# A change to a kernel

A Trainium2 kernel in Tile for eight cores. Each change is traced through the code before it is run; then its result is given, and at the end why.

## The inputs

From the reference program:

~~~python
kernel_name = 'mk_conv_preact_d2_conv_nchw64_ce596e'
_drawn_inputs = setup_float32
def setup_float32(seed: int = 0):
    np.random.seed(seed)
    _w = jnp.asarray
    def _rec_inputs():
        import jax
        import jax.numpy as jnp
        _gk = jax.random.key(0)
        x = 1.508e-05 + 1 * jax.random.normal(jax.random.fold_in(_gk, 1), (16, 64, 256, 256), jnp.float32)
        return x
    x = _rec_inputs()
    def _L0_conv_setup():
        import jax, jax.numpy as jnp
        import numpy as np
        from jax import lax
        EPS = 1e-08
        def _depthwise_sobel(x):
            c = x.shape[1]
            kx = jnp.array([[-1.0, 0.0, 1.0], [-2.0, 0.0, 2.0], [-1.0, 0.0, 1.0]], dtype=x.dtype)
            ky = jnp.array([[1.0, 2.0, 1.0], [0.0, 0.0, 0.0], [-1.0, -2.0, -1.0]], dtype=x.dtype)
            wx = jnp.tile(kx[None, None], (c, 1, 1, 1))
            wy = jnp.tile(ky[None, None], (c, 1, 1, 1))
            dn = lax.conv_dimension_numbers(x.shape, wx.shape, ('NCHW', 'OIHW', 'NCHW'))
            gx = lax.conv_general_dilated(x, wx, window_strides=(1, 1), padding='SAME', dimension_numbers=dn, feature_group_count=c)
            gy = lax.conv_general_dilated(x, wy, window_strides=(1, 1), padding='SAME', dimension_numbers=dn, feature_group_count=c)
            return jnp.sqrt(gx * gx + gy * gy + EPS)
        key = jax.random.key(0)
        x = jax.random.normal(key, (16, 64, 256, 256), dtype=jnp.float32)
        return {'x': x}
    _L0_conv_all = _L0_conv_setup()
    _L0_conv_in = {k: v for k, v in _L0_conv_all.items() if k in ()}
    del _L0_conv_all
    def _L1_conv_setup():
        import jax, jax.numpy as jnp
        import numpy as np
        NC = 64
        B, H, W = (32, 128, 128)
        key = jax.random.key(0)
        kx, = jax.random.split(key, 1)
        x = jax.random.normal(kx, (B, NC, H, W), dtype=jnp.float32)
        exp_param = jnp.eye(NC, dtype=jnp.float32)[:, :, None, None]
        bias = jnp.zeros((NC, 1, 1), dtype=jnp.float32)
        return {'x': x, 'exp_param': exp_param, 'bias': bias}
    _L1_conv_all = _L1_conv_setup()
    _L1_conv_in = {k: v for k, v in _L1_conv_all.items() if k in ('exp_param', 'bias', )}
    del _L1_conv_all
    return {
        "x": x,
        "L1_conv_exp_param": _L1_conv_in["exp_param"],
        "L1_conv_bias": _L1_conv_in["bias"],
    }
def setup_float32(seed=0):
    import zlib
    import numpy as np
    out = dict(_drawn_inputs(seed))
    spreads = {'L1_conv_bias': (0.0, 0.419)}
    factors = {}
    for name, (base, spread) in spreads.items():
        noise = np.random.default_rng([zlib.crc32(name.encode()), seed]).standard_normal(out[name].shape)
        drawn = base * np.exp(spread * noise) if base else spread * noise
        out[name] = jnp.asarray(drawn.astype(out[name].dtype))
    for name, factor in factors.items():
        out[name] = (out[name] * factor).astype(out[name].dtype)
    return out
def setup_inputs():
    return {k: jnp.asarray(v).astype(jnp.bfloat16) for k, v in setup_float32(0).items()}
~~~

## The kernel

This version passes the check below.

~~~python
import contextlib
import math
import numpy as np
import concourse.bass as bass
import concourse.tile as tile
from concourse import mybir
from concourse.libnrt import get_dma_mask_from_physical, logical_to_physical_core_id
BF = mybir.dt.bfloat16
F32 = mybir.dt.float32
AF = mybir.ActivationFunctionType
ALU = mybir.AluOpType
NB = 16
C = 64
W = 256
RPC = 32
HR = 16
WP = W + 2
NPX = HR * W
CH = 1024
NCH = NPX // CH
ND = 6
NG = 8
NP = 4
NX = 4
DEPTH = 3
CREDIT = 4.0
SLACK = 0.1
GROUPS = [list(range(8))]
def input_shard_spec():
    return {}
def _tables():
    ident = np.eye(128, dtype=np.float32)
    ch = np.arange(128) % C
    grp = (ch[:, None] // 2 == ch[None, :] // 2).astype(np.float32) / 32.0
    flags = np.ones((8, 128, 2), dtype=np.float32)
    flags[0, :64, 0] = 0.0
    flags[7, 64:, 1] = 0.0
    return ident, grp, flags
def _credit_signals():
    table = [()] * 128
    for base in range(0, 128, 8):
        zero = logical_to_physical_core_id(base, 0)
        to = []
        for q in range(1, 8):
            one = logical_to_physical_core_id(base + q, 0)
            mask = get_dma_mask_from_physical(zero, one)
            engines = [e for e in range(16) if mask >> e & 1]
            to.append((one, engines[q % len(engines)]))
        table[zero] = tuple(to)
    return tuple(table)
COST = dict(
    conv=("PE", 2.36, "p", None), square=("ACT", 0.92, "sq", "p"), add=("DVE", 0.34, None, "sq"),
    stats1=("DVE", 0.6, None, None), mag_ln=("ACT", 1.13, "ls", None), mag_exp=("ACT", 0.95, None, "ls"),
    x1=("DVE", 0.6, None, None), stats2=("DVE", 0.6, None, None), aggr1=("DVE", 0.12, None, None), pack1=("DVE", 0.13, None, None),
    aggr2=("DVE", 0.12, None, None), pack2=("DVE", 0.13, None, None), exch1=("POOL", 0.1, None, None), exch2=("POOL", 0.1, None, None),
    tot1=("PE", 0.15, "sm", None), sum1=("DVE", 0.1, None, "sm"), pads=("DVE", 0.13, None, None), cols=("DVE", 0.15, None, None),
    var1=("DVE", 0.13, None, None), fix0=("DVE", 0.26, None, None), fix17=("DVE", 0.26, None, None), edge=("DVE", 0.34, None, None),
    eps1=("DVE", 0.07, None, None), inv1=("DVE", 0.07, None, None),
    d=("POOL", 3.5, None, None), load=("POOL", 2.0, None, None), **{"pass": ("POOL", 0.4, None, None)}, tot2=("PE", 0.15, "sm", None),
    sum2=("DVE", 0.1, None, "sm"), var2=("DVE", 0.13, None, None), scales=("ACT", 0.55, None, None), shift=("DVE", 0.1, None, None),
    y=("DVE", 0.46, "y", None), bias=("DVE", 0.4, None, None), ln=("ACT", 1.04, None, None),
    mm=("PE", 0.53, "p", None), exp=("ACT", 0.93, None, "p"), o=("DVE", 0.6, None, "y"), send=("POOL", 0.4, None, None),
)
BUFS = dict(p=3, sq=3, ls=1, sm=2, y=2)
BIAS = {"aggr2": 5, "bias": -2, "var2": 5, "square": 25, "ln": 5, "shift": -20, "mag_ln": 0, "conv": -1, "o": -13, "x1": -17, "cols": -1, "pack2": 10, "exp": 7, "mag_exp": 4, "tot1": 20, "load": -17, "pack1": -14, "scales": -18, "eps1": 23, "var1": 2, "inv1": -6, "sum2": 24, "fix17": -16, "y": 21, "d": -6, "pads": 28, "add": 0, "exch1": 2, "aggr1": 0, "mm": 18, "exch2": 15, "fix0": 21, "stats1": -6, "sum1": -4, "edge": -15, "stats2": -10, "tot2": -6}
URGENT = {}
HOP = 0.13
GATHER = 7.0
EARLY = 3.0
FLIGHT = 6.5
STORE = 5.85
FINE, PAIRS, WIDE = {0: 2, 2: 2, 4: 2, 6: 1, 7: 1}, {0: 2, 2: 2, 4: 2, 6: 2}, {0: 4, 4: 2, 6: 2}
S_PARTS = [FINE, FINE] + [WIDE] * (NB - 3) + [FINE]
HALF, WHOLE = {0: 1, 1: 1, 2: 1, 3: 1}, {0: 2, 2: 2}
B_PARTS = [HALF] * 2 + [WHOLE] * (NB - 3) + [HALF]
def _x1_parts(i):
    parts = {}
    for k, n in S_PARTS[i].items():
        for a in range(k, k + n, 2):
            parts[a] = (k, min(2, k + n - a))
    return parts
def _cost(key):
    name, i = key[:2]
    cost = COST[name][1]
    if name in ("mag_ln", "mag_exp"):
        cost += 0.43 * (S_PARTS[i][key[2]] - 2)
    if name == "ln":
        cost += 0.86 * (B_PARTS[i][key[2]] - 1)
    if name == "x1" and _x1_parts(i)[key[2]][1] == 1:
        cost -= 0.27
    return cost
def _graph():
    deps = {}
    def op(key, *after):
        deps[key] = [one if isinstance(one[-1], float) else (one, HOP) for one in after if one]
    for k in range(2, 8):
        op(("stats1", 1, k))
    for i in range(NB):
        head = [("cols", i), ("edge", i)] if i else []
        for k in range(8):
            op(("conv", i, k), *head, ("d", i, k // 4) if i else None)
            op(("square", i, k), ("conv", i, k))
            op(("add", i, k), ("square", i, k))
            if i + 2 < NB:
                op(("stats1", i + 2, k), (("pass", i + 2), 4.0) if i + 2 >= NX else (("load", i + 2), 9.0) if i + 2 > 2 else None)
        for k, n in S_PARTS[i].items():
            op(("mag_ln", i, k), *(("add", i, a) for a in range(k, k + n)), ("inv1", i) if i else None)
            op(("mag_exp", i, k), ("mag_ln", i, k))
        for a, (k, n) in _x1_parts(i).items():
            op(("x1", i, a), ("mag_exp", i, k))
            for b in range(a, a + n):
                op(("stats2", i, b), ("x1", i, a))
        for q, n in B_PARTS[i].items():
            op(("ln", i, q), *(("y", i, p) for p in range(q, q + n)))
            for p in range(q, q + n):
                op(("mm", i, p), ("ln", i, q))
        for q in range(4):
            op(("y", i, q), ("shift", i), ("y", i, q - 1) if q % 2 else None)
            op(("bias", i, q), ("y", i, q), ("stats2", i, 2 * q), ("stats2", i, 2 * q + 1))
            op(("exp", i, q), ("mm", i, q))
            op(("o", i, q), ("exp", i, q), ("bias", i, q))
        op(("aggr2", i), *(("stats2", i, k) for k in range(8)))
        op(("pack2", i), ("aggr2", i))
        op(("exch2", i), ("pack2", i))
        op(("tot2", i), (("exch2", i), GATHER if i else EARLY))
        op(("sum2", i), ("tot2", i))
        op(("var2", i), ("sum2", i))
        op(("scales", i), ("var2", i))
        op(("shift", i), ("scales", i))
        if i:
            op(("aggr1", i), *(("stats1", i, k) for k in range(2 if i == 1 else 0, 8)))
            op(("pack1", i), ("aggr1", i))
            op(("exch1", i), ("pack1", i))
            op(("tot1", i), (("exch1", i), GATHER if i > 2 else EARLY))
            op(("sum1", i), ("tot1", i))
            op(("pads", i), ("sum1", i))
            op(("cols", i), ("sum1", i), ("aggr1", i))
            op(("fix0", i), ("pads", i))
            op(("fix17", i), ("pads", i))
            op(("edge", i), ("fix0", i), ("fix17", i), ("conv", i - 2, 7) if i > 1 else None)
            op(("var1", i), ("sum1", i))
            op(("eps1", i), ("var1", i))
            op(("inv1", i), ("eps1", i))
            for h in range(2):
                there = (("pass", i), 4.0) if i >= NX else (("load", i), 9.0) if i > 2 else None
                op(("d", i, h), there, ("conv", i - 2, 4 * h + 3) if i > 1 else None)
        if NX <= i + 3 < NB:
            op(("pass", i + 3), (("load", i + 3), 8.0))
        if i + 3 < NB:
            op(("load", i + 3), *((("x1", i - 1, a) for a in _x1_parts(i - 1)) if i else ()), ("conv", i - 1, 7) if i else None)
        for c in range(NCH):
            op(("send", i, c), ("o", i, c))
    return deps
def _order():
    deps = _graph()
    after = {key: [] for key in deps}
    for key, before in deps.items():
        for one, lag in before:
            after[one].append((key, lag))
    due = {}
    def latest(key):
        if key not in due:
            t = STORE * (NCH * key[1] + key[2]) if key[0] == "send" else 1e6
            for one, lag in after[key]:
                t = min(t, latest(one) - lag - _cost(key))
            due[key] = t
        return due[key]
    for key in sorted(deps, key=lambda one: -one[1]):
        latest(key)
    end, free = {}, dict.fromkeys(("PE", "ACT", "DVE", "POOL"), 0.0)
    taken = {name: [] for name in BUFS}
    holder, stored, order, gone, halves = {}, [], [], 0.0, {}
    gives = dict(square=("conv", "p"), add=("square", "sq"), mag_exp=("mag_ln", "ls"), sum1=("tot1", "sm"),
                 sum2=("tot2", "sm"), exp=("mm", "p"), o=("y", "y"))
    waiting = {key: len(before) for key, before in deps.items()}
    ready = {key for key, n in waiting.items() if n == 0}
    def start(key):
        name = key[0]
        engine, _, take, _ = COST[name]
        t = free[engine]
        for one, lag in deps[key]:
            t = max(t, end[one] + lag)
        if name == "y" and key[2] % 2:
            take = None
        if take is not None and len(taken[take]) >= BUFS[take]:
            back = taken[take][-BUFS[take]]
            if back is None:
                return None
            t = max(t, back + HOP)
        if name == "add" and key[2] == 0 and key[1] >= 4:
            n = NCH * (key[1] - 4) + NCH - 1
            if len(stored) <= n:
                return None
            t = max(t, stored[n] + 2.0)
        if name == "send":
            n = NCH * key[1] + key[2]
            if len(stored) < n:
                return None
            t = max(t, gone)
            if n >= ND:
                t = max(t, stored[n - ND] + CREDIT)
        return t
    while ready:
        options = [(t, key) for key in ready if (t := start(key)) is not None]
        first = {}
        for t, key in options:
            engine = COST[key[0]][0]
            first[engine] = min(first.get(engine, 1e9), t)
        engine = min(first, key=first.get)
        t, key = min(
            (one for one in options if COST[one[1][0]][0] == engine and one[0] <= first[engine] + SLACK),
            key=lambda one: (due[one[1]] - BIAS.get(one[1][0], 0.0) - URGENT.get(one[1][:2], 0.0), one[1]),
        )
        name = key[0]
        _, _, take, give = COST[name]
        cost = _cost(key)
        end[key] = free[engine] = t + cost
        if name == "send":
            gone = t + FLIGHT - 1.5
        if name in ("exch1", "exch2"):
            end[key] = max(end[key], gone)
        if name == "y" and key[2] % 2:
            take = None
        if name == "o":
            halves[key[1], key[2] // 2] = halves.get((key[1], key[2] // 2), 0) + 1
            give = give if halves[key[1], key[2] // 2] == 2 else None
        if take is not None:
            holder[key] = len(taken[take])
            taken[take].append(None)
        if give is not None:
            kind, buf = gives[name]
            key_of = (key[1], key[2] // 2 * 2) if name == "o" else key[1:]
            taken[buf][holder[(kind, *key_of)]] = end[key]
        if name == "send":
            stored.append(max(stored[-1] if stored else 0.0, t + FLIGHT) + STORE)
        order.append((t, len(order), key))
        ready.discard(key)
        for one, _ in after[key]:
            waiting[one] -= 1
            if waiting[one] == 0:
                ready.add(one)
    assert len(order) == len(deps)
    return [key for _, _, key in sorted(order)]
def kernel(tc: tile.TileContext, ins: dict, outs: list) -> None:
    nc = tc.nc
    x = ins["x"]
    out = outs[0]
    ident_np, grp_np, flags_np = _tables()
    signals = _credit_signals()
    ident_d = nc.inline_tensor(ident_np, name="ident_tab")
    grp_d = nc.inline_tensor(grp_np, name="grp_tab")
    flags_d = nc.inline_tensor(flags_np, name="flags_tab")
    with contextlib.ExitStack() as es:
        cp = es.enter_context(tc.sbuf_pool(name="const", bufs=1))
        wp = es.enter_context(tc.sbuf_pool(name="wp", bufs=3))
        yp = es.enter_context(tc.sbuf_pool(name="yp", bufs=2))
        x1p = es.enter_context(tc.sbuf_pool(name="x1p", bufs=4))
        sp = es.enter_context(tc.sbuf_pool(name="small", bufs=3))
        lp = es.enter_context(tc.sbuf_pool(name="land", bufs=1))
        pp = es.enter_context(tc.psum_pool(name="pp", bufs=3))
        ps = es.enter_context(tc.psum_pool(name="ps", bufs=2))
        xbs = [lp.tile([128, HR + 2, WP], BF, name="xt%d" % k) for k in range(NX)]
        stage = lp.tile([128, HR + 2, WP], BF, name="stage")
        lands = [lp.tile([128, 7, CH], BF, name="land%d" % k) for k in range(ND)]
        sts = [lp.tile([128, 2], F32, name="st%d" % k) for k in range(NG)]
        gaths = [lp.tile([128, 8, 2], F32, name="gath%d" % k) for k in range(NG)]
        shared = [t[:] for t in (*lands, *gaths, *xbs)]
        nsems = 2 * NB + 2 * NX + 2 * ND + NG + NP
        cc = es.enter_context(tc.collective(replica_groups=GROUPS, shared_outs=shared, sems=nsems))
        es.enter_context(tc.manual_schedule())
        xsems, xcreds, lsems = cc.sems[:NX], cc.sems[NX : 2 * NX], cc.sems[2 * NX : 2 * NX + ND]
        ssems = cc.sems[2 * NX + ND : 2 * NX + ND + NG]
        psems = cc.sems[2 * NX + ND + NG : 2 * NX + ND + NG + NP]
        csems = cc.sems[2 * NX + ND + NG + NP : 2 * NX + 2 * ND + NG + NP]
        sems = iter(cc.sems[2 * NX + 2 * ND + NG + NP :])
        xts = {}
        def load(i, behind=None):
            xt = xbs[i % NX]
            cut = (0, 8, 17) if i == 0 else (0, 17)
            for arm in tc.SwitchCoreId([mybir.EngineType.SP], n=128):
                lo = RPC * (arm.logical % 8)
                dmas = []
                for a, b in zip(cut, cut[1:]):
                    dmas.append(nc.sync.dma_start(out=xt[0:64, 1 + a : 1 + b, 1:257], in_=x[i, :, lo + a : lo + b, :]))
                    c = min(b, 16)
                    dmas.append(nc.sync.dma_start(out=xt[64:128, 1 + a : 1 + c, 1:257], in_=x[i, :, lo + 16 + a : lo + 16 + c, :]))
                for p, row, at in ((0, 0, lo - 1), (64, 0, lo + 15), (64, 17, lo + RPC)):
                    at %= 256
                    dmas.append(nc.sync.dma_start(out=xt[p : p + 64, row : row + 1, 1:257], in_=x[i, :, at : at + 1, :]))
                if behind is not None:
                    tc.add_manual_dep(
                        dmas[0].ins, behind.ins.name,
                        mybir.DependencyInfo(mybir.DependencyClass.Sync, mybir.DependencyReason.DATA),
                        reason="the exchange goes first",
                    )
            xts[i] = xt
        def load_static(dst, i, r):
            lo, hi = RPC * r, RPC * r + RPC
            a = 1 if r == 0 else 0
            nc.gpsimd.dma_start(out=dst[0:64, a:18, 1:257], in_=x[i, :, lo - 1 + a : lo + 17, :])
            b = 17 if r == 7 else 18
            nc.gpsimd.dma_start(out=dst[64:128, 0:b, 1:257], in_=x[i, :, lo + 15 : lo + 15 + b, :])
        def load_late(i):
            xt = xbs[i % NX]
            for arm in tc.SwitchCoreId([mybir.EngineType.Pool], n=128):
                r = arm.logical % 8
                base = arm.logical - r
                one = logical_to_physical_core_id(base + 1, arm.node_id_4)
                if r == 0:
                    cc.remote_sem_update(
                        xcreds[i % NX], pid=one % 8, routing_id=arm.pa.rid,
                        dma_engine_mask=get_dma_mask_from_physical(arm.pa.phys, one), release=[xt[:]],
                    )
                    continue
                load_static(xt, i, r)
                if r == 1:
                    load_static(stage, i, 0)
            xts[i] = xt
        def pass_on(i):
            xt = xbs[i % NX]
            xsem, xcred = xsems[i % NX], xcreds[i % NX]
            for arm in tc.SwitchCoreId([mybir.EngineType.Pool], n=128):
                r = arm.logical % 8
                base = arm.logical - r
                one = logical_to_physical_core_id(base + 1, arm.node_id_4)
                zero = logical_to_physical_core_id(base, arm.node_id_4)
                if r == 0:
                    cc.wait_inc(xsem, bin(get_dma_mask_from_physical(one, zero)).count("1"), acquire=[xt[:]])
                elif r == 1:
                    cc.wait_inc(xcred, bin(get_dma_mask_from_physical(zero, one)).count("1"), block_collective=True)
                    cc.remote_dma(
                        xt[:], stage[:], remote_sem=xsem, pid=zero % 8, routing_id=arm.pa.rid,
                        dma_engine_mask=get_dma_mask_from_physical(arm.pa.phys, zero),
                    )
        idf = cp.tile([128, 128], F32, name="idf")
        grp = cp.tile([128, 128], F32, name="grp")
        fl = cp.tile([128, 2], F32, name="fl")
        ebd = cp.tile([128, 128], BF, name="ebd")
        bias_b = cp.tile([128, 1], BF, name="bias_b")
        bias = cp.tile([128, 1], F32, name="bias")
        nfl = cp.tile([128, 2], F32, name="nfl")
        zer = cp.tile([128, HR + 2, 2], BF, name="zer")
        eps8 = cp.tile([128, 1], F32, name="eps8")
        eps5 = cp.tile([128, 1], F32, name="eps5")
        lnt = cp.tile([128, 1], F32, name="lnt")
        warm = cp.tile([128, 512], BF, name="warm")
        wt = {v: cp.tile([128, 128], BF, name="w%d" % int(v + 2)) for v in (1.0, 2.0, -1.0, -2.0)}
        dts = [cp.tile([128, HR, WP], BF, name="d%d" % k) for k in range(2)]
        nc.scalar.dma_start(out=idf[:], in_=ident_d[:, :])
        load(0)
        nc.scalar.dma_start(out=grp[:], in_=grp_d[:, :])
        pid = nc.sync.partition_id()
        nc.sync.dma_start(out=fl[:], in_=flags_d[bass.ds(pid, 1), :, :].rearrange("a p f -> (a p) f"))
        nc.vector.memset(warm[:], 0.0)
        nc.vector.memset(ebd[:], 0.0)
        e2 = ins["L1_conv_exp_param"].rearrange("i j a b -> i (j a b)")
        bi = ins["L1_conv_bias"].rearrange("c a b -> c (a b)")
        for h in range(2):
            nc.scalar.dma_start(out=bias_b[h * 64 : h * 64 + 64, :], in_=bi)
            nc.scalar.dma_start(out=ebd[h * 64 : h * 64 + 64, h * 64 : h * 64 + 64], in_=e2)
        nc.vector.memset(zer[:], 0.0)
        nc.vector.memset(stage[:, 0, :], 0.0)
        nc.vector.memset(stage[:, :, 0:258:257], 0.0)
        nc.vector.memset(eps8[:], 1e-8)
        nc.vector.memset(eps5[:], 1e-5)
        nc.vector.memset(lnt[:], math.log(0.1))
        for k in range(2):
            nc.vector.memset(dts[k][:, :, 0:258:257], 0.0)
        for v in wt:
            nc.vector.tensor_scalar(out=wt[v][:], in0=idf[:], scalar1=v, scalar2=None, op0=ALU.mult)
        nex, open_ex, idx1, idx2 = [0], [], {}, {}
        def aggr(bn, n=8):
            st = sts[nex[0] % NG]
            nc.vector.bn_aggr(out=st[:], in_=bn[:, 0:n])
            nex[0] += 1
            return nex[0] - 1
        def pack(n):
            st = sts[n % NG]
            return nc.vector.scalar_tensor_tensor(
                out=st[:, 1:2], in0=st[:, 0:1], scalar=st[:, 0:1], in1=st[:, 1:2], op0=ALU.mult, op1=ALU.add
            )
        def exchange(n):
            open_ex.append(n)
            if len(open_ex) > 2:
                sent(open_ex.pop(0))
            st, gath = sts[n % NG], gaths[n % NG]
            sem = next(sems)
            inc = cc.remote_dma_broadcast_einops(
                gath[:], st[:], remote_sem=sem, repeat="R p f -> S p R f", local_sem=ssems[n % NG]
            )
            cc.wait_inc(sem, inc, acquire=[gath[:]])
            return gath
        def sent(n):
            cc.wait_inc(
                ssems[n % NG], nc.gpsimd.remote_dma_broadcast_local_sem_inc,
                acquire_for_writing=[sts[n % NG][:]], block_collective=True,
            )
        def totals(gath):
            tot = ps.tile([128, 8, 2], F32, name="sm", tag="sm")
            nc.tensor.matmul(tot[:], grp[:], gath[:], start=True, stop=True)
            return tot
        def sums(tot, sc):
            nc.vector.tensor_reduce(
                out=sc[:, 0:2], in_=tot[:].rearrange("p r f -> p f r"), axis=mybir.AxisListType.X, op=ALU.add
            )
        def minus_var(sc):
            nc.vector.scalar_tensor_tensor(
                out=sc[:, 2:3], in0=sc[:, 0:1], scalar=sc[:, 0:1], in1=sc[:, 1:2], op0=ALU.mult, op1=ALU.subtract
            )
        ps_of, sqs, bn1s, bn2s, g1, g2, scs, x1s, sc2s, lss, t1s, t2s = {}, {}, {}, {}, {}, {}, {}, {}, {}, {}, {}, {}
        def stats1(i, k):
            if k == 0:
                bn1s[i] = sp.tile([128, 8, 6], F32, name="bn1")
            nc.vector.bn_stats(out=bn1s[i][:, k, :], in_=xts[i][:, 1 + 2 * k : 3 + 2 * k, 1:257])
        def d_main(i, eng, r0=1, r1=15):
            xt, d = xts[i], dts[i % 2]
            eng.tensor_tensor(out=d[:, r0:r1, 1:257], in0=xt[:, r0:r1, 1:257], in1=xt[:, r0 + 2 : r1 + 2, 1:257], op=ALU.subtract)
        def tot1(i):
            t1s[i] = totals(g1.pop(i))
        def sum1(i):
            scs[i] = sp.tile([128, 8], F32, name="sc1")
            sums(t1s.pop(i), scs[i])
        def pads(i):
            nc.vector.tensor_scalar(out=scs[i][:, 5:7], in0=nfl[:], scalar1=scs[i][:, 0:1], scalar2=None, op0=ALU.mult)
        def cols(i):
            nc.vector.tensor_scalar(out=xts[i][:, :, 0:258:257], in0=zer[:], scalar1=scs[i][:, 0:1], scalar2=None, op0=ALU.add)
        def var1(i):
            minus_var(scs[i])
        def fix0(i):
            row = xts[i][:, 0, 1:257]
            nc.vector.tensor_scalar(out=row, in0=row, scalar1=fl[:, 0:1], scalar2=scs[i][:, 5:6], op0=ALU.mult, op1=ALU.add)
        def fix17(i):
            row = xts[i][:, 17, 1:257]
            nc.vector.tensor_scalar(out=row, in0=row, scalar1=fl[:, 1:2], scalar2=scs[i][:, 6:7], op0=ALU.mult, op1=ALU.add)
        def edge(i):
            xt, d = xts[i], dts[i % 2]
            nc.vector.tensor_tensor(out=d[:, 0:16:15, 1:257], in0=xt[:, 0:16:15, 1:257], in1=xt[:, 2:18:15, 1:257], op=ALU.subtract)
        def eps1(i):
            sc = scs[i]
            nc.vector.tensor_scalar(out=sc[:, 3:4], in0=sc[:, 2:3], scalar1=-1.0, scalar2=1e-5, op0=ALU.mult, op1=ALU.add)
        def inv1(i):
            nc.vector.reciprocal(out=scs[i][:, 4:5], in_=scs[i][:, 3:4])
        def conv(i, k):
            xt, d = xts[i], dts[i % 2]
            p = pp.tile([128, 1024], F32, name="p", tag="p")
            r = 2 * k
            gx, gy = p[:, 0:512], p[:, 512:1024]
            taps = [
                (gx, 1.0, xt[:, r : r + 2, 2:258], True, False),
                (gx, 1.0, xt[:, r + 2 : r + 4, 2:258], False, False),
                (gy, 1.0, d[:, r : r + 2, 0:256], True, False),
                (gy, 1.0, d[:, r : r + 2, 2:258], False, False),
                (gy, 2.0, d[:, r : r + 2, 1:257], False, True),
                (gx, 2.0, xt[:, r + 1 : r + 3, 2:258], False, False),
                (gx, -1.0, xt[:, r : r + 2, 0:256], False, False),
                (gx, -1.0, xt[:, r + 2 : r + 4, 0:256], False, False),
                (gx, -2.0, xt[:, r + 1 : r + 3, 0:256], False, True),
            ]
            for o, w, src, st, sp_ in taps:
                nc.tensor.matmul(o, wt[w][:], src, start=st, stop=sp_)
            ps_of[i, k] = p
        def square(i, k):
            sq = wp.tile([128, 1024], BF, name="sq")
            nc.scalar.activation(out=sq[:], in_=ps_of.pop((i, k))[:], func=AF.Square)
            sqs[i, k] = sq
        def add(i, k):
            sq = sqs.pop((i, k))
            if k == 0:
                x1s[i] = x1p.tile([128, NPX], BF, name="x1")
                bn2s[i] = sp.tile([128, 8, 6], F32, name="bn2")
            nc.vector.tensor_tensor(out=x1s[i][:, k * 512 : k * 512 + 512], in0=sq[:, 0:512], in1=sq[:, 512:1024], op=ALU.add)
        def mag_ln(i, k):
            a, n = k * 512, S_PARTS[i][k] * 512
            ls = wp.tile([128, 2048], F32, name="ls", bufs=1)
            nc.scalar.activation(out=ls[:, 0:n], in_=x1s[i][:, a : a + n], func=AF.Ln, scale=scs[i][:, 4:5], bias=eps8[:])
            lss[i, k] = ls
        def mag_exp(i, k):
            a, n = k * 512, S_PARTS[i][k] * 512
            nc.scalar.activation(out=x1s[i][:, a : a + n], in_=lss.pop((i, k))[:, 0:n], func=AF.Exp, scale=0.5)
        def x1_add(i, k):
            n = _x1_parts(i)[k][1]
            s3 = x1s[i][:, k * 512 : (k + n) * 512].rearrange("p (r w) -> p r w", w=W)
            nc.vector.tensor_tensor(out=s3, in0=s3, in1=xts[i][:, 1 + 2 * k : 1 + 2 * (k + n), 1:257], op=ALU.add)
        def stats2(i, k):
            nc.vector.bn_stats(out=bn2s[i][:, k, :], in_=x1s[i][:, k * 512 : k * 512 + 512])
        def aggr1(i, n=8):
            idx1[i] = aggr(bn1s.pop(i), n)
        def pack1(i):
            return pack(idx1[i])
        def exch1(i):
            g1[i] = exchange(idx1[i])
        def aggr2(i):
            idx2[i] = aggr(bn2s.pop(i))
        def pack2(i):
            pack(idx2[i])
        def exch2(i):
            g2[i] = exchange(idx2[i])
        def tot2(i):
            t2s[i] = totals(g2.pop(i))
        def sum2(i):
            sc2s[i] = sp.tile([128, 8], F32, name="sc2")
            sums(t2s.pop(i), sc2s[i])
        def var2(i):
            minus_var(sc2s[i])
        def back_scales(i):
            sc = sc2s[i]
            nc.scalar.activation(out=sc[:, 4:5], in_=sc[:, 2:3], func=AF.Ln, scale=-1.0, bias=eps5[:])
            nc.scalar.activation(out=sc[:, 7:8], in_=sc[:, 4:5], func=AF.Exp, scale=0.5, bias=lnt[:])
            nc.scalar.activation(out=sc[:, 6:7], in_=sc[:, 4:5], func=AF.Exp, scale=-0.5)
        def back_shift(i):
            sc = sc2s[i]
            nc.vector.tensor_tensor(out=sc[:, 1:2], in0=sc[:, 7:8], in1=sc[:, 0:1], op=ALU.subtract)
        ys = {}
        def y_of(i, q, n=1):
            return ys[i, q // 2][:, q % 2 * 1024 : (q % 2 + n) * 1024]
        def back_y(i, q):
            sc = sc2s[i]
            if q % 2 == 0:
                ys[i, q // 2] = yp.tile([128, 2048], BF, name="y")
            x1c = x1s[i][:, q * 1024 : q * 1024 + 1024]
            nc.vector.tensor_scalar(out=y_of(i, q), in0=x1c, scalar1=sc[:, 1:2], scalar2=sc[:, 7:8], op0=ALU.add, op1=ALU.max)
        def back_bias(i, q):
            x1c = x1s[i][:, q * 1024 : q * 1024 + 1024]
            nc.vector.tensor_scalar(out=x1c, in0=x1c, scalar1=bias[:], scalar2=None, op0=ALU.add)
        def back_ln(i, q):
            y = y_of(i, q, B_PARTS[i][q])
            nc.scalar.activation(out=y, in_=y, func=AF.Ln, scale=sc2s[i][:, 6:7])
        def back_mm(i, q):
            y = y_of(i, q)
            p = pp.tile([128, 1024], F32, name="p", tag="p")
            for a in (0, 512):
                nc.tensor.matmul(p[:, a : a + 512], ebd[:], y[:, a : a + 512], start=True, stop=True)
            ps_of[i, q, "b"] = p
        def back_exp(i, q):
            nc.scalar.activation(out=y_of(i, q), in_=ps_of.pop((i, q, "b"))[:], func=AF.Exp)
        def back_o(i, q):
            x1c = x1s[i][:, q * 1024 : q * 1024 + 1024]
            nc.vector.tensor_tensor(out=x1c, in0=y_of(i, q), in1=x1c, op=ALU.add)
        out_v = out.rearrange("b c (R q r) w -> b q c R (r w)", R=8, q=2 * NCH)
        done = {}
        sources = []
        def send(i, c):
            n = i * NCH + c
            o = x1s[i][:, c * CH : c * CH + CH]
            land, sem, credit = lands[n % ND], lsems[n % ND], csems[n % ND]
            if n >= ND:
                cc.remote_sem_update_broadcast(credit, signals=signals, release=[land[:]])
            sources.append(o)
            for arm in tc.SwitchCoreId([mybir.EngineType.Pool, mybir.EngineType.SP], n=128):
                r = arm.logical % 8
                base = arm.logical - r
                if n >= ND:
                    cc.wait_inc(credit, 1, block_collective=True)
                if r:
                    tgt = logical_to_physical_core_id(base, arm.node_id_4)
                    mask = get_dma_mask_from_physical(arm.pa.phys, tgt)
                    inc = bin(mask).count("1")
                    def left(m):
                        cc.wait_inc(psems[m % NP], inc, acquire_for_writing=[sources[m]], block_collective=True)
                    if n:
                        left(n - 1)
                    cc.remote_dma(
                        land[:, r - 1], o, remote_sem=sem, pid=tgt % 8, routing_id=arm.pa.rid, dma_engine_mask=mask,
                        local_sem=psems[n % NP],
                    )
                    if n == NB * NCH - 1:
                        left(n)
                    continue
                me = arm.pa.phys
                inc = 0
                for q in range(1, 8):
                    src = logical_to_physical_core_id(base + q, arm.node_id_4)
                    inc += bin(get_dma_mask_from_physical(src, me)).count("1")
                cc.wait_inc(sem, inc, acquire=[land[:]])
                stores = []
                for h in range(2):
                    p0, at = h * 64, h * NCH + c
                    stores.append(nc.sync.dma_start(out=out_v[i, at, :, 0], in_=o[p0 : p0 + 64, :]))
                    stores.append(nc.sync.dma_start(out=out_v[i, at, :, 1:8], in_=land[p0 : p0 + 64]))
                for one in stores:
                    mine = done.setdefault(base, [])
                    if len(mine) >= DEPTH:
                        tc.add_manual_dep(
                            one.ins, mine[-DEPTH].ins.name,
                            mybir.DependencyInfo(mybir.DependencyClass.Sync, mybir.DependencyReason.DATA),
                            reason="few stores queued",
                        )
                    mine.append(one)
        nc.scalar.preload_act_table_set("natural_log_exp_and_others")
        load(1)
        def keep_warm(n, src):
            p = pp.tile([128, 1024], F32, name="p", tag="p")
            for _ in range(n):
                nc.tensor.matmul(p[:, 0:512], warm[:, 0:128], src, start=True, stop=True)
        keep_warm(15, warm[:])
        d_main(0, nc.gpsimd, 1, 9)
        for k in range(6):
            stats1(0, k)
        acc = cp.tile([128, 2], F32, name="acc")
        for m, (fn, scale) in enumerate(((AF.Identity, 1.0 / NPX), (AF.Square, NPX ** -0.5))):
            sq = wp.tile([128, 1024], BF, name="sq")
            nc.scalar.activation(
                out=sq[:].rearrange("p (r w) -> p r w", w=W), in_=xts[0][:, 13:17, 1:257], func=fn, scale=scale, accum_out=acc[:, m : m + 1]
            )
        aggr1(0, 6)
        pack1(0)
        st = sts[idx1[0]]
        packed = nc.vector.scalar_tensor_tensor(out=st[:], in0=st[:], scalar=0.75, in1=acc[:], op0=ALU.mult, op1=ALU.add)
        exch1(0)
        keep_warm(16, xts[0][:, 9:11, 1:257])
        d_main(0, nc.vector, 9, 15)
        nc.vector.tensor_scalar(out=nfl[:], in0=fl[:], scalar1=-1.0, scalar2=1.0, op0=ALU.mult, op1=ALU.add)
        nc.vector.tensor_copy(out=bias[:], in_=bias_b[:])
        load(2, packed)
        stats1(1, 0)
        stats1(1, 1)
        tot1(0)
        keep_warm(7, xts[0][:, 9:11, 1:257])
        for fn in (sum1, pads, cols, fix0, fix17, var1, edge, eps1, inv1):
            fn(0)
        def late(i):
            (load if i < NX else load_late)(i)
        def d_pool(i, h):
            d_main(i, nc.gpsimd, *((1, 8), (8, 15))[h])
        steps = dict(
            conv=conv, square=square, add=add, stats1=stats1, mag_ln=mag_ln, mag_exp=mag_exp, x1=x1_add, stats2=stats2,
            aggr1=aggr1, pack1=pack1, exch1=exch1, aggr2=aggr2, pack2=pack2, exch2=exch2, tot1=tot1, sum1=sum1, pads=pads, cols=cols,
            var1=var1, fix0=fix0, fix17=fix17, edge=edge, eps1=eps1, inv1=inv1, d=d_pool, load=late, tot2=tot2, sum2=sum2, var2=var2,
            scales=back_scales, shift=back_shift, y=back_y, bias=back_bias, ln=back_ln, mm=back_mm, exp=back_exp, o=back_o,
            send=send, **{"pass": pass_on},
        )
        for name, *args in _order():
            steps[name](*args)
        for n in open_ex:
            sent(n)
~~~

## The check

Each version is built for the chip and then run in the instruction-level simulator with its race detector on. The run must end, and the outputs must be finite and agree with the reference within bounds. A version can fail by a data race, a semaphore race, a deadlock, NaN or inf, wrong values, a read of memory that it has not written, or a refusal by the build. The simulator fills memory that was never written with NaN and refuses most reads of bytes that still belong to an earlier tile. Tile gives a tile its slot at its first write; tiles of one tag take their slots in the order in which the code first writes them, while other ready work may be reordered; a deadlock over slots is found when the kernel is built.

## Change 1, to the kernel above

~~~diff
--- before.py
+++ after.py
@@ -275,7 +275,7 @@
         sems = iter(cc.sems[2 * NX + 2 * ND + NG + NP :])
         xts = {}
         def load(i, behind=None):
-            xt = xbs[i % NX]
+            xt = xbs[i % NX] if i else stage
             cut = (0, 8, 17) if i == 0 else (0, 17)
             for arm in tc.SwitchCoreId([mybir.EngineType.SP], n=128):
                 lo = RPC * (arm.logical % 8)
@@ -346,21 +346,17 @@
         warm = cp.tile([128, 512], BF, name="warm")
         wt = {v: cp.tile([128, 128], BF, name="w%d" % int(v + 2)) for v in (1.0, 2.0, -1.0, -2.0)}
         dts = [cp.tile([128, HR, WP], BF, name="d%d" % k) for k in range(2)]
+        load(0)
         nc.scalar.dma_start(out=idf[:], in_=ident_d[:, :])
-        load(0)
         nc.scalar.dma_start(out=grp[:], in_=grp_d[:, :])
+        nc.scalar.preload_act_table_set("natural_log_exp_and_others")
         pid = nc.sync.partition_id()
         nc.sync.dma_start(out=fl[:], in_=flags_d[bass.ds(pid, 1), :, :].rearrange("a p f -> (a p) f"))
         nc.vector.memset(warm[:], 0.0)
         nc.vector.memset(ebd[:], 0.0)
         e2 = ins["L1_conv_exp_param"].rearrange("i j a b -> i (j a b)")
         bi = ins["L1_conv_bias"].rearrange("c a b -> c (a b)")
-        for h in range(2):
-            nc.scalar.dma_start(out=bias_b[h * 64 : h * 64 + 64, :], in_=bi)
-            nc.scalar.dma_start(out=ebd[h * 64 : h * 64 + 64, h * 64 : h * 64 + 64], in_=e2)
         nc.vector.memset(zer[:], 0.0)
-        nc.vector.memset(stage[:, 0, :], 0.0)
-        nc.vector.memset(stage[:, :, 0:258:257], 0.0)
         nc.vector.memset(eps8[:], 1e-8)
         nc.vector.memset(eps5[:], 1e-5)
         nc.vector.memset(lnt[:], math.log(0.1))
@@ -586,8 +582,10 @@
                             reason="few stores queued",
                         )
                     mine.append(one)
-        nc.scalar.preload_act_table_set("natural_log_exp_and_others")
         load(1)
+        for h in range(2):
+            nc.sync.dma_start(out=bias_b[h * 64 : h * 64 + 64, :], in_=bi)
+            nc.sync.dma_start(out=ebd[h * 64 : h * 64 + 64, h * 64 : h * 64 + 64], in_=e2)
         def keep_warm(n, src):
             p = pp.tile([128, 1024], F32, name="p", tag="p")
             for _ in range(n):
~~~

### Trace

1. The hunks in order.
 - `load`: image 0 goes into `stage`, images 1 to 3 into `xbs[1..3]`; `xts[0]` becomes `stage`.
 - `load(0)` is issued before the `idf` DMA; they sit on SP and ACT.
 - `preload_act_table_set` moves up on ACT.
 - The ACT DMAs of `bias_b` and `ebd` leave their old place.
 - Two memsets of `stage` (row 0; columns 0 and 257) go.
 - The old preload line goes, and the four small DMAs reappear on SP after `load(1)`.

2. Small DMAs. `ebd` is zeroed by `nc.vector.memset(ebd[:], 0.0)`, traced before the DMA into its two diagonal blocks, so Tile orders that write pair. `bias_b` is first read by `tensor_copy(out=bias[:], in_=bias_b[:])`, after `load(1)`. `ebd` is first read in `back_mm`. Both are plain copies without a cast, legal on SP. The preload names the set holding both Ln and Exp. These close.

3. Is `stage` fully written before image 0 uses it? `load(0)` with cut (0, 8, 17) writes lower-half rows 1 to 17, upper-half rows 1 to 16, then rows 0 lower, 0 upper and 17 upper, columns 1 to 256, with `at %= 256` wrapping at the image ends. All 18 rows are finite on every core. Columns 0 and 257 come from `cols(0)`, which reads `zer`, before `conv(0, 0)`. The pre-`cols` readers (`stats1`, `d_main`, `keep_warm`, the accumulating activations) take columns 1:257. Closed.

4. Do the removed memsets matter on core 1, where `stage` relays core 0's images? `load_static(stage, i, 0)` has a = 1, so lower row 0 keeps image 0's row after `fix0(0)`, which is finite. The edge columns keep the mean from `cols(0)`. After the pass, core 0 runs `fix0(4)` with `flags[0, :64, 0] = 0.0`: finite times 0 is 0. `cols(4)` overwrites the columns. The old zeros are not needed.

5. Can `load_late(4)` overwrite `stage` while image 0 still needs it? `_graph` places `("load", 4)` after every `("x1", 0, a)` and after `("conv", 0, 7)`; those readers precede the write in the emitted order, and Tile tracks the WAR on the tile. Later relays keep their old order.

6. Who now writes `xbs[0]` first? Previously `load(0)` did, on all 18 rows. Now the first writer is `load_late(4)`, since 4 % 4 = 0. Core 0 receives the whole tile from `stage`. Cores 1 to 6 have a = 0 and b = 18, so rows 0 to 17 of both halves are filled. Core 7 has `b = 17 if r == 7 else 18`: the upper half gets rows 0 to 16 only. Row 17, partitions 64 to 127, columns 1 to 256 has no write on core 7.

7. Does any other line fill that row before a read? `cols(4)` writes only columns 0 and 257. The passing kernel held a finite leftover there from `load(0)`, whose row-17 DMA wrapped 256 to 0. For `xbs[1..3]` that still holds through `load(1..3)`; for `xbs[0]` it is gone.

8. First reader: `fix17(4)` reads `xts[4][:, 17, 1:257]` and computes row × `fl[:, 1:2]` + sc. `flags[7, 64:, 1] = 0.0` was meant to discard the row, but unwritten bytes hold NaN, and NaN × 0 is NaN. `stats1(4, 7)` takes rows 15 and 16, so the statistics do not meet it earlier. `edge(4)` then reads row 17 into `d` row 15, and `conv(4, 7)` takes both; NaN enters the gradient, `x1`, `stats2(4, 7)` and, through the exchange, the totals on every core.

9. Remaining place: on core 0, `release=[xt[:]]` in `load_late(4)` now names a tile with no earlier local write. `xbs` are among `shared`, as are `lands` and `gaths`, which also receive remote data without a local first write. Whether the builder objects to a release without a prior local write is not visible, so nothing rests on it.

10. Weighing: the staging of image 0 and the moved DMAs hold. The certain fault, on every schedule, is core 7's row 17 of `xbs[0]` at image 4. It is a read of never-written bytes, and because such bytes are filled with NaN and multiplied by a zero flag, it should show itself as NaN; reporting it as an unwritten read is the near alternative. The forecast is a failure by NaN.

Verdict before the run: it produces NaN or inf (chance of passing: 5 in 100).

### Result

The version read memory that it had not written, or went out of bounds.

~~~text
concourse.bass_interp.WorkerFailure: Worker process crashed during simulation: 8 (exit code 1)
Worker 8 raised RuntimeError: Attempt to read data for sbuf tensor xt0_118 (id: 6) accessed memory that's partially uninitialized
~~~

## Trying a fix

Steps 6 to 8 found this fault. The message's `xt0_118` is `xbs[0]`, partially uninitialized in row 17, partitions 64 to 127, on core 7, which `Worker 8` likely denotes, counting from one. The `load` redirection set it off; `fix17(4)` needs a finite value there.

~~~diff
--- before.py
+++ after.py
@@ -358,4 +358,5 @@
         bi = ins["L1_conv_bias"].rearrange("c a b -> c (a b)")
         nc.vector.memset(zer[:], 0.0)
+        nc.vector.memset(xbs[0][:, 17, :], 0.0)
         nc.vector.memset(eps8[:], 1e-8)
         nc.vector.memset(eps5[:], 1e-5)
~~~

Row 17 of `xbs[0]` becomes zero before `load_late(4)`, and core 7's upper half keeps it, so `fix17(4)` and later uses read written bytes. On core 0 the credit releases `xt[:]` after the memset, which orders core 1's remote write. No tile or semaphore is added. What remains is a fault that the crash hid, such as one in the relay through `stage`; a pass is likely. Chance of passing: 90 in 100.

The patched version passed the check.

The pass confirms that the memset gives `fix17(4)` written bytes on core 7; the patched version was not run on a chip. It cures the fault, since the program itself now writes the row. It keeps image 0 in `stage`. The memset covers all 128 partitions, more than the missing half-row; on core 7 `load_static` overwrites columns 1 to 256 of the lower half afterwards. That worker numbers start at one remains a guess.

## Why change 1 failed

The rule is the simulator's: a read of unwritten SBUF bytes such as `fix17`'s is refused, and a flag of 0 in `fix17` discards only finite values. Before the change, `(64, 17, lo + RPC)` gave 224 + 32 = 256 on core 7, and `at %= 256` fetched finite image row 0. On a chip (not run) harm depends on the leftover bits: finite bits vanish under the 0 flag, NaN or inf bits would spread.

The trace in hindsight. The trace found the right cause and forecast the wrong form. Steps 6 to 8 decided it, with the place of the unwritten bytes and `fix17(4)` as first reader.

False: step 10, "The forecast is a failure by NaN"; the simulator raised a RuntimeError at the read, which the step held as "the near alternative". The spread in step 8, "NaN enters the gradient", was not reached.

Step 9's doubt is settled: the build accepted the release, since simulation began. The patched version keeps image 0 in `stage` without the two removed memsets, and its pass agrees with steps 3 to 5. No second fault showed.

To carry over. When a first load moves to another buffer, check per core which bytes of the old buffer only that load wrote, including rows that a later partial load skips and a zero flag is meant to discard.
